# A change to a kernel

A Trainium2 kernel in raw Bass. Each change is traced through the code before it is run; then its result is given, and at the end why.

## The inputs

From the reference program:

~~~python
kernel_name = 'mk_adaln_d1_jaxref_r4_b2df3d'
~~~

The reference program's inputs, by name, type and shape:

~~~text
L0_attn_x: float32 [2, 2048, 256]
L0_attn_Wq: float32 [256, 256]
L0_attn_bq: float32 [256]
L0_attn_Aq: float32 [8, 256]
L0_attn_Bq: float32 [256, 8]
L0_attn_Wk: float32 [256, 256]
L0_attn_bk: float32 [256]
L0_attn_Ak: float32 [8, 256]
L0_attn_Bk: float32 [256, 8]
L0_attn_Wv: float32 [256, 256]
L0_attn_bv: float32 [256]
L0_attn_Av: float32 [8, 256]
L0_attn_Bv: float32 [256, 8]
L0_attn_Wo: float32 [256, 256]
L0_attn_bo: float32 [256]
L0_attn_Ao: float32 [8, 256]
L0_attn_Bo: float32 [256, 8]
L0_ffn_gate_w: float32 [8, 256]
L0_ffn_shared_gate: float32 [512, 256]
L0_ffn_shared_up: float32 [512, 256]
L0_ffn_shared_down: float32 [256, 512]
L0_ffn_r_gate: float32 [8, 512, 256]
L0_ffn_r_up: float32 [8, 512, 256]
L0_ffn_r_down: float32 [8, 256, 512]
L0_c: float32 [2, 256]
L0_wmod: float32 [256, 1536]
~~~

## The kernel

This version passes the check below. Parts that the changes do not touch are left out, as marked.

~~~python
from contextlib import ExitStack
import numpy as np
import concourse.bass as bass
from concourse import mybir
F32 = mybir.dt.float32
BF16 = mybir.dt.bfloat16
U32 = mybir.dt.uint32
ALU = mybir.AluOpType
ACT = mybir.ActivationFunctionType
AX = mybir.AxisListType
P = 128
B, S, D = 2, 2048, 256
H, DH = 16, 16
R = 8
LORA_SCALE = 2.0
F, E = 512, 8
T = B * S
HALF = D // P
FC = F // P
CH = 512
NCH = T // CH
CPB = S // CH
TPC = CH // P
NT = T // P
KT = S // P
NH = B * H
NTILE = NT + E - 1
NSLOT = NTILE * P
ZERO = 3
EPS = 1e-5
AHEAD = 2
HROWS = 4 * DH
LROWS = 2 * DH
HT = KT // 2
HS = S // 2
PAIRS = HT * CPB
LEAD = 12
UNITS = 2 * PAIRS
STACK = 16 * 8
LOWS = 16 * 6
MROWS = LOWS + 16 * 4
UQ = 2 * D // P
EARLY = 2 * CPB
SLOTS = 6
BESIDE = 8
TAGS = 4
XW = D + TAGS
RING = 3
TURN_AT = 2
NSC = 4
NX = 4
NB = 3
# ... lines 53 to 58 stand in the diff
class Region:
    def __init__(self, nc, start, end):
        self.nc, self.at, self.end = nc, start, end
    def __call__(self, name, shape, dt=F32):
        size = int(np.prod(shape[1:])) * (2 if dt == BF16 else 4)
        t = self.nc.alloc_sbuf_tensor_at(name, shape, dt, offset=self.at)
        self.at += -(-size // 32) * 32
        assert self.at <= self.end, name
        return t
class Steps:
    def __init__(self, eng, sem):
        self.eng, self.sem, self.count, self.loop = eng, sem, 0, None
    def __call__(self, ins):
        ins.then_inc(self.sem, 1)
        self.count += 1
        self.eng.wait_ge(self.sem, self.count if self.loop is None else self.loop + self.count)
    def turns(self, index, per):
        self.loop, self.first = index * per, self.count
    def close(self, trips, per):
        assert self.count == self.first + per, (self.count, self.first, per)
        self.count, self.loop = self.first + trips * per, None
class Ring:
    def __init__(self):
        self.place, self.released = {}, []
        count = {"dve": 0, "act": 0}
        for n in range(NH + 1):
            for m in range(PAIRS if n < NH else 0):
                for u in range(2):
                    self.add((n, m, u), "dve", count)
                if n and m == TURN_AT:
                    self.add((n - 1, "turned"), "act", count)
        self.add((NH - 1, "turned"), "act", count)
        self.total = count
    def add(self, what, engine, count):
        self.place[what] = len(self.released)
        count[engine] += 1
        self.released.append((engine, count[engine]))
    def bank(self, what):
        return 4 + self.place[what] % RING
    def made(self, what):
        return self.place[what] + 1
    def taken(self, what):
        return self.released[self.place[what]][1]
def buffers(name, shape, dt, region, n=2):
    return [region(f"{name}{i}", shape, dt) for i in range(n)]
def block_kernel(nc, io, out):
    with ExitStack() as ctx:
        def sem(name):
            return ctx.enter_context(nc.semaphore(name))
        ps = ctx.enter_context(nc.psum_tensor("ps", [P, 8, 512], F32))
        def scratch(name, shape, dt=F32):
            return nc.dram_tensor(name, shape, dt, kind="Internal").ap()
        qk_dram = scratch("qk_parts", (2, 3, B * D, S), BF16)
        o_dram = scratch("head_out", (NH, P, CH))
        rl_dram = scratch("inverse_sums", (NH * CPB, CH))
        n2_dram = scratch("n2_rows", (NCH, P, TPC, D))
        mod_dram = scratch("ffn_modulation", (B, 2, D))
        x1_dram = scratch("x1_rows", (NCH, P, TPC, D))
        xg_dram = scratch("biased_rows", (CPB, P, TPC, D))
        x2_dram = scratch("x2_rows", (T + P, D))
        xs_dram = scratch("sorted_in", (NSLOT, XW))
        top = nc.sbuf_usable_end // 32 * 32
        queries_at = top - NB * 2 * 2 * HS
        expert_bytes = E * 4 * (2 * HALF * F + FC * D)
        experts_at = top - expert_bytes
        held = Region(nc, -(-nc.sbuf_base // 32) * 32, experts_at)
        ident = held("ident", [P, P])
        eps = held("eps", [P, 1])
        woT = held("woT", [P, HALF, D])
        gateT = held("gateT", [P, HALF, E])
        rowmod = held("rowmod", [P, B, 4, D])
        gbo = held("gbo", [P, B, D])
        colffn = held("colffn", [P, B, 2, HALF])
        wgT = held("wgT", [P, HALF, F])
        wuT = held("wuT", [P, HALF, F])
        wdT = held("wdT", [P, FC, D])
        ones = held("ones", [P, P])
        zero_row = held("zero_row", [P, XW])
        sums = held("sums", [P, CH])
        tags = held("tags", [P, NT + 1, TAGS])
        iotas = held("iotas", [P, E + NT + NTILE])
        stage_at = held.at
        r = Region(nc, stage_at, experts_at)
        v_all = r("v_all", [P, NT, D])
        order = ((NH - 2) % NB, (NH - 3) % NB, (NH - 1) % NB)
        vs = {n: r(f"vs{n}", [P, KT, 32]) for n in order[:2]}
        k_high, k_low = {}, {}
        for n in order:
            k_high[n], k_low[n] = r(f"k_high{n}", [P, S], BF16), r(f"k_low{n}", [P, S], BF16)
        vs[order[2]] = r(f"vs{order[2]}", [P, KT, 32])
        mb = buffers("mb", [KT, 2, P], BF16, r, NB)
        head_out = r("head_out_sb", [P, CH])
        prob_at = r.at
        prob = r("prob", [P, 2, S])
        mx = buffers("mx", [P, KT, CPB], F32, r)
        mneg = r("mneg", [P, KT])
        r = Region(nc, queries_at, top)
        q_high = buffers("q_high", [P, HS], BF16, r, NB)
        q_low = buffers("q_low", [P, HS], BF16, r, NB)
        r = Region(nc, experts_at, queries_at)
        cT = r("cT", [P, HALF, B])
        cS = r("cS", [P, HALF, B])
        cB = r("cB", [P, HALF, B, P])
        wmod = r("wmod", [P, HALF, 6 * D])
        wT = r("wT", [P, 4, HALF, D])
        wqkv = r("wqkv", [P, 3, HALF, D])
        bqk = r("bqk", [P, 4])
        bqk_in = r("bqk_in", [P, 4])
        bv_row = r("bv_row", [P, D])
        bo_row = r("bo_row", [P, D])
        colmod = r("colmod", [P, 2, HALF, B])
        gtmp_at = r.at
        x_t = [v_all[:, KT + TPC * g:KT + TPC * (g + 1), :] for g in range(CPB)]
        x_t += [t[:] for t in buffers("x_t", [P, TPC, D], F32, r, CPB)]
        hT = buffers("hT", [P, HALF, CH], F32, r)
        qf = buffers("qf", [P, CH], F32, r, UQ)
        parts = buffers("parts", [P, 3, CH], BF16, r, SLOTS)
# ... lines 176 to 181 stand in the diff
        gtmp = Region(nc, gtmp_at, queries_at)("gtmp", [P, 2, B, 2, D])
        r = Region(nc, prob_at, experts_at)
        rest = buffers("rest", [P, CH], F32, r, UQ)
        adapters_at = r.at
        loA = r("loA", [R, 4, D])
        loB = r("loB", [R, 4, D])
        r = Region(nc, adapters_at, experts_at)
        hT += [r(f"hT{n}", [P, HALF, CH]) for n in range(2, CPB)]
        r = Region(nc, experts_at, top)
        rgT = r("rgT", [P, E, HALF, F])
        ruT = r("ruT", [P, E, HALF, F])
        rdT = r("rdT", [P, E, FC, D])
        late_at = experts_at - 4 * (P + NT * E)
        r = Region(nc, late_at, experts_at)
        before = r("before", [P, P])
        logits = r("logits", [P, NT, E])
        down_at = top - E * 4 * FC * D
        up_at = down_at - E * 4 * HALF * F
        r = Region(nc, up_at, down_at)
        l_in = buffers("l_in", [P, HALF, CH], F32, r, CPB)
        o_in = buffers("o_in", [P, HALF, CH], F32, r, CPB)
        xg = buffers("xg", [P, TPC, D], F32, Region(nc, down_at, queries_at), CPB)
        o_first = buffers("o_first", [P, HALF, CH], F32, Region(nc, stage_at, stage_at + 4 * KT * D), CPB)
        r = Region(nc, stage_at, late_at)
        h2T = r("h2T", [P, HALF, T])
        after_h2T = r.at
        xg += [r(f"xg{g}", [P, TPC, D]) for g in range(CPB, NCH)]
        n2 = buffers("n2", [P, TPC, D], F32, r, NN2)
        after_n2 = r.at
        sgate = buffers("sgate", [P, CH], F32, r)
        hid = [r("hid0", [P, FC, CH])]
        onehot = r("onehot", [P, NT, E])
        ra = r("ra", [P, NT, E])
        rb = r("rb", [P, NT, E])
        rt = r("rt", [P, NT, E])
        rmax = r("rmax", [P, NT])
        rix = r("rix", [P, NT])
        slot = r("slot", [P, NT], U32)
        cmp8 = r("cmp8", [P, E, NT])
        segs = r("segs", [P, 4, E])
        tcmp = r("tcmp", [P, NTILE, E])
        tile_f = r("tile_f", [P, NTILE])
        tile_e = r("tile_e", [P, NTILE], U32)
        cix = buffers("cix", [P, 1], U32, r, NX)
        stats2 = buffers("stats2", [P, TPC, 6], F32, r)
        mv2 = r("mv2", [P, NCH, TPC, 2])
        std2 = r("std2", [P, NCH, TPC])
        shift2 = r("shift2", [P, NCH, TPC])
        xs = [r("xs0", [P, XW])]
        eout = buffers("eout", [P, D], F32, Region(nc, after_n2, after_n2 + 2 * 4 * CH), NX)
        r = Region(nc, after_h2T, after_n2)
        xr = buffers("xr", [P, TPC, D], F32, r)
        hid.append(r("hid1", [P, FC, CH]))
        ymod = r("ymod", [P, TPC, D])
        sc_x = buffers("sc_x", [P, XW], F32, r, NSC)
        xs += [r(f"xs{n}", [P, XW]) for n in range(1, NX)]
        r = Region(nc, stage_at, after_h2T)
        xsT = buffers("xsT", [P, HALF, P], F32, r)
        esig = buffers("esig", [P, FC, P], F32, r)
        ehT = buffers("ehT", [P, FC, P], F32, r)
        x2_in = buffers("x2_in", [P, D], F32, r, NX)
        gsel = buffers("gsel", [P, D], F32, r)
        gate_w = buffers("gate_w", [P, HALF, F], F32, r)
        up_w = buffers("up_w", [P, HALF, F], F32, r)
        block = ctx.enter_context(nc.Block())
        s_chain = {e: sem(f"chain_{e}") for e in ("dve", "pool")}
        s_hold = sem("s_hold")
        s_eps = sem("s_eps")
        s_adapters = sem("s_adapters")
        s_const = sem("s_const")
        s_bv = sem("s_bv")
        s_wT = sem("s_wT")
        s_wT_late = sem("s_wT_late")
        s_wmod = sem("s_wmod")
# ... lines 256 to 261 stand in the diff
        s_weff = sem("s_weff")
        s_mrow = sem("s_mrow")
        s_mcol = sem("s_mcol")
        s_colmod = sem("s_colmod")
        s_mod = sem("s_mod")
        s_gates = sem("s_gates")
        s_x = [sem(f"s_xload{g}") for g in range(NCH)]
        s_var = sem("s_var")
        s_std = sem("s_std")
        s_norm = sem("s_norm")
        s_xn_free = sem("s_xn_free")
        s_hT = sem("s_hT")
        s_unit = sem("s_unit")
        s_qbank_free = sem("s_qbank_free")
        s_rest = sem("s_rest")
        s_mid = sem("s_mid")
        s_qf_free = sem("s_qf_free")
        s_parts = [sem(f"s_parts{o}") for o in range(SLOTS)]
        s_v = sem("s_v")
        s_vbank_free = sem("s_vbank_free")
        s_stack = [sem(f"s_stack{p}") for p in range(NB)]
        s_stack_first = sem("s_stack_first")
        s_rows = sem("s_rows")
        s_ones = sem("s_ones")
        s_vs = sem("s_vs")
        s_max = sem("s_max")
        s_ring = sem("s_ring")
        s_turned = sem("s_turned")
        s_mb = sem("s_mb")
        s_neg = sem("s_neg")
        s_mrows = [sem(f"s_mrows{p}") for p in range(NB)]
        s_score = sem("s_score")
        s_exp_free = sem("s_exp_free")
        s_prob_free = sem("s_prob_free")
        s_head = sem("s_head")
        s_hstore = sem("s_hstore")
        s_expert = sem("s_expert")
        s_expert_late = sem("s_expert_late")
        s_zero = sem("s_zero")
        s_sums = sem("s_sums")
        s_rl = sem("s_rl")
        s_rlst = sem("s_rlst")
        s_wo = sem("s_wo")
        s_modst = sem("s_modst")
        s_colffn = sem("s_colffn")
        s_xin = sem("s_xin")
        s_xb = sem("s_xb")
        s_xgst = sem("s_xgst")
        s_xg = sem("s_xg")
        s_oin = sem("s_oin")
        s_on = sem("s_on")
        s_olast = [sem(f"s_olast{c}") for c in range(CPB)]
        s_onlast = sem("s_onlast")
        s_op = sem("s_op")
        s_x1 = sem("s_x1")
        s_x1st = sem("s_x1st")
        s_var2 = sem("s_var2")
        s_std2 = sem("s_std2")
        s_shift2 = sem("s_shift2")
        s_n2 = sem("s_n2")
        s_n2st = [sem(f"s_n2st{u}") for u in range(NN2)]
        s_n2T = sem("s_n2T")
        s_h2T = sem("s_h2T")
        s_lgp = sem("s_lgp")
        s_lg = sem("s_lg")
        s_before = sem("s_before")
        s_oh = sem("s_oh")
        s_rank = sem("s_rank")
        s_route = sem("s_route")
        s_sig = sem("s_sig")
        s_scaled = sem("s_scaled")
        s_shifted = sem("s_shifted")
        s_scx = [sem(f"s_scx{u}") for u in range(NSC)]
        s_scat = [sem(f"s_scat{u}") for u in range(NSC)]
        s_xr = [sem(f"s_xr{u}") for u in range(2)]
        s_gu = sem("s_gu")
        s_silu = sem("s_silu")
        s_gu_free = sem("s_gu_free")
        s_y = sem("s_y")
        s_x2 = sem("s_x2")
        s_x2st = [sem(f"s_x2st{u}") for u in range(2)]
        s_xs = [sem(f"s_xs{u}") for u in range(NX)]
        s_xsc = sem("s_xsc")
        s_xs_free = sem("s_xs_free")
        s_xsT = sem("s_xsT")
        s_egate = sem("s_egate")
        s_eup = sem("s_eup")
        s_esig = sem("s_esig")
        s_ehT = sem("s_ehT")
        s_gate_w = sem("s_gate_w")
        s_up_w = sem("s_up_w")
        s_ey = sem("s_ey")
        s_eout = sem("s_eout")
        s_sel = sem("s_sel")
        s_ix = sem("s_ix")
        s_x2in = [sem(f"s_x2in{u}") for u in range(NX)]
        s_out = sem("s_out")
        s_ost = [sem(f"s_ost{u}") for u in range(NX)]
# ... lines 360 to 366 stand in the diff
        rows = lambda dram, t, n: dram[bass.ds(t * P, n * P), :].rearrange("(t p) d -> p t d", p=P)
        def root(act, g, n=1):
            act.wait_ge(s_var, g + n)
            act.activation(std[:, g:g + n, :], mv[:, g:g + n, :, 1], ACT.Sqrt, bias=eps[:, 0:1]).then_inc(s_std, n)
        def moments(dve, step, g):
            dve.wait_ge(s_x[g], 16)
            for t in range(TPC):
                st = dve.bn_stats(stats[g % 2][:, t, :], x_t[g][:, t, :])
            step(st)
            hold(dve)
            for t in range(TPC):
                a = dve.bn_aggr(mv[:, g, t, :], stats[g % 2][:, t, :])
            a.then_inc(s_var, 1)
        def normalize(dve, step, g):
            dve.wait_ge(s_std, g + 1)
            step(dve.reciprocal(std[:, g, :], std[:, g, :]))
            for t in range(TPC):
                a = dve.tensor_scalar(x_t[g][:, t, :], x_t[g][:, t, :], mv[:, g, t, 0:1], std[:, g, t:t + 1],
                                      ALU.subtract, ALU.mult)
            a.then_inc(s_norm, 1)
        def load_rows(eng, g):
            eng.dma_start(x_t[g], rows(io["x"], g * TPC, TPC)).then_inc(s_x[g], 16)
        def parts_stored(eng, units):
# ... lines 390 to 395 stand in the diff
                sp.dma_start(dst[:], src).then_inc(s_const, 16)
            sp.dma_start(wT[:, 0:2], io["wT"][:, 0:2]).then_inc(s_wT, 16)
            load_rows(sp, 1)
            load_rows(sp, 2)
            sp.dma_start(wT[:, 2:4], io["wT"][:, 2:4]).then_inc(s_wT_late, 16)
            load_rows(sp, 3)
            dst, src = first_loads[-1]
            sp.dma_start(dst[:], src).then_inc(s_bv, 16)
            for g in range(CPB, NCH):
                load_rows(sp, g)
            sp.dma_start(wmod[:, :, 512:], io["wmod"][:, :, 512:]).then_inc(s_wrow, 16)
        def setup_scalar(act):
# ... lines 408 to 416 stand in the diff
        def adapt(pe, first):
            for m in range(first, first + 2):
                for k in range(HALF):
                    mm = pe.matmul(ps[:, 4 + m, k * D:(k + 1) * D], loA[:, m, k * P:(k + 1) * P], loB[:, m, :],
                                   start=True, stop=True)
            mm.then_inc(s_lora, 1)
        def turn_chunk(pe, g):
            pe.wait_ge(s_norm, g + 1)
            wait(pe, s_hT, g)
            for k in range(HALF):
                for t in range(TPC):
# ... lines 428 to 436 stand in the diff
                for k in range(HALF):
# ... lines 438 to 445 stand in the diff
                for m in range(first, first + 2):
                    dst = wqkv[:, m] if m < 3 else woT[:]
                    w = dve.scalar_tensor_tensor(dst.rearrange("p k d -> p (k d)"), ps[:, 4 + m, :], LORA_SCALE,
                                                 wT[:, m].rearrange("p k d -> p (k d)"), ALU.mult, ALU.add)
                w.then_inc(s_weff, 1)
            step(dve.memset(eps[:], EPS))
            dve.memset(ones[:], 1.0)
            step(dve.memset(zero_row[:, 0:D], 0.0))
# ... lines 454 to 470 stand in the diff
            effective(2)
            dve.wait_ge(s_csilu, 1)
            dve.tensor_copy(cB[:], cS[:].unsqueeze(3).to_broadcast([P, HALF, B, P])).then_inc(s_crow, 1)
        def scale_modulation(pool, step):
            pool.wait_ge(s_mod, 4)
            step(pool.tensor_scalar(rowmod[:, :, 2, :], rowmod[:, :, 2, :], 1.0, None, ALU.add))
        def gate(pool, step, v):
            g, mag, sign = rowmod[:, :, v, :], gtmp[:, 0, :, v // 3, :], gtmp[:, 1, :, v // 3, :]
            step(pool.tensor_scalar(sign, g, 0.0, 2.0, ALU.is_ge, ALU.mult))
            step(pool.tensor_scalar(sign, sign, -1.0, None, ALU.add))
            step(pool.tensor_tensor(mag, sign, g, ALU.mult))
            step(pool.tensor_scalar(mag, mag, 0.25, None, ALU.max))
            step(pool.tensor_tensor(g, sign, mag, ALU.mult))
        def gate_bias(pool):
            pool.tensor_tensor(gbo[:], rowmod[:, :, 0, :], bo_row[:].unsqueeze(1).to_broadcast([P, B, D]),
                               ALU.mult).then_inc(s_gates, 1)
            pool.wait_ge(s_gates, 1)
        def project_sync(sp):
            def store(g, *which):
                for o in which:
                    n, half = unit(g, o), o % 2
                    sp.wait_ge(s_qf_free, UQ + n + 1)
                    dst = qk_dram[o // 2].rearrange("s (b c) t -> c s b t", b=B)
                    b, j = g // CPB, g % CPB
                    sp.dma_start(dst[half * P:(half + 1) * P, :, b:b + 1, j * CH:(j + 1) * CH].squeeze(2),
                                 parts[n % SLOTS][:]).then_inc(s_parts[n % SLOTS], 16)
            for g in range(CPB):
                store(g, 0, 2)
            parts_stored(sp, EARLY)
            stack_high(sp, (0, 0), 0)
            store(0, 1)
            store(0, 3)
            stack_low(sp, (0, 0), 0)
            store(1, 1)
            stack_low(sp, (0, 0), 1)
            store(1, 3)
            stack_high(sp, (0, 1), 0)
            store(2, 1)
            stack_high(sp, (0, 1), 1)
            store(2, 3)
            stack_low(sp, (0, 1), 0)
            store(3, 1)
            stack_low(sp, (0, 1), 1)
            store(3, 3)
            for dst, src in late_loads:
                sp.dma_start(dst[:], src).then_inc(s_late, 16)
            for g in range(CPB, NCH - 1):
                store(g, *range(UQ))
            store(NCH - 1, 0, 1)
            maxima(sp, (0, 0))
            store(NCH - 1, 2, 3)
        def project_tensor(pe):
            pe.sem_inc(s_v, 1)
            def qk(g, o, pair=None):
                n = unit(g, o)
                pe.wait_ge(s_qbank_free, n + 1)
                for k in range(HALF):
                    if k and pair is not None:
                        max_pair(pe, (0, 0), pair)
                    mm = pe.matmul(ps[:, 2 + n % 2, :], wqkv[:, o // 2, k, (o % 2) * P:(o % 2 + 1) * P],
                                   hT[g % CPB][:, k, :], start=(k == 0), stop=(k == 1))
                mm.then_inc(s_unit, 1)
            def modulation(c):
                wait(pe, s_mod, c - 1)
                for k in range(HALF):
                    mm = pe.matmul(ps[:, c % 2, :], cB[:, k, c // 2, :],
                                   wmod[:, k, (c % 2 + 1) * 512:(c % 2 + 2) * 512], start=(k == 0), stop=(k == 1))
                mm.then_inc(s_mrow, 1)
            def v(g, half):
                pe.wait_ge(s_vbank_free, 2 * g + half + 1)
                for c in range(2):
                    t = 2 * half + c
                    for k in range(HALF):
                        mm = pe.matmul(ps[:, 7, c * D:(c + 1) * D], hT[g % CPB][:, k, t * P:(t + 1) * P],
                                       wqkv[:, 2, k, :], start=(k == 0), stop=(k == 1))
# ... lines 546 to 556 stand in the diff
                    turn_chunk(pe, CPB)
                for i in range(2):
                    qk(g, 1 + 2 * i)
                    v(g, i)
            for g in range(CPB, NCH - 1):
                turn_chunk(pe, g + 1)
                pe.wait_ge(s_hT, g + 1)
                for i in range(2):
                    m = 10 * (g - CPB) + 5 * i
                    qk(g, 2 * i, m)
                    max_pair(pe, (0, 0), m + 1)
                    qk(g, 2 * i + 1, m + 2)
                    max_pair(pe, (0, 0), m + 3)
                    v(g, i)
                    max_pair(pe, (0, 0), m + 4)
            g = NCH - 1
            pe.wait_ge(s_hT, NCH)
            pe.wait_ge(s_crow, 1)
            pe.wait_ge(s_wrow, 16)
            qk(g, 0)
            max_pair(pe, (0, 0), PAIRS - 2)
            modulation(0)
            max_pair(pe, (0, 0), PAIRS - 1)
            qk(g, 1)
            max_pair(pe, (0, 1), 0)
            v(g, 0)
            max_pair(pe, (0, 1), 1)
            modulation(1)
            max_pair(pe, (0, 1), 2)
            turn_maxima(pe, (0, 0))
            qk(g, 2)
            max_pair(pe, (0, 1), 3)
            modulation(2)
            max_pair(pe, (0, 1), 4)
            qk(g, 3)
            max_pair(pe, (0, 1), 5)
            v(g, 1)
            max_pair(pe, (0, 1), 6)
            modulation(3)
            max_pair(pe, (0, 1), 7)
        def project_scalar(act):
            act.sem_inc(s_qbank_free, AHEAD)
            for o in range(SLOTS):
                act.sem_inc(s_parts[o], 16)
            act.wait_ge(s_colmod, 1)
            def modulate(g):
                act.wait_ge(s_xn_free, g + 1)
                wait(act, s_v, 1 + 2 * (g - CPB + 1))
                b = g // CPB
                for k in range(HALF):
                    a = act.activation(hT[g % CPB][:, k, :], ps[:, k, :], ACT.Identity,
                                       bias=colmod[:, 0, k, b:b + 1], scale=colmod[:, 1, k, b:b + 1])
                a.then_inc(s_hT, 1)
            def take(g, o):
                n = unit(g, o)
                slot, bank, scale = n % UQ, 2 + n % 2, 0.25 if o < 2 else 1.0
                act.wait_ge(s_unit, n + 1)
                act.wait_ge(s_qf_free, n + 1)
                act.activation(qf[slot][:], ps[:, bank, :], ACT.Identity, bias=bqk[:, o:o + 1], scale=scale)
                act.wait_ge(s_parts[n % SLOTS], 16 * (n // SLOTS + 1))
                act.activation(parts[n % SLOTS][:, 0, :], ps[:, bank, :], ACT.Identity, bias=bqk[:, o:o + 1],
                               scale=scale).then_inc(s_qbank_free, 1)
            def take_modulation(c):
                act.wait_ge(s_mrow, c + 1)
                act.copy(rowmod[:].rearrange("p b v d -> p (b v d)")[:, c * 512:(c + 1) * 512],
                         ps[:, c % 2, :]).then_inc(s_mod, 1)
            def middle(n):
                act.wait_ge(s_rest, n + 1)
# ... lines 625 to 639 stand in the diff
            root(act, CPB, NCH - CPB)
            for g in range(CPB):
                if g == CPB - 1:
                    modulate(CPB)
                take(g, 1)
                if g:
                    middle(unit(g - 1, 3))
                take(g, 3)
                middle(unit(g, 1))
                if g == 0:
                    parts_stored(act, EARLY)
                    stack_high(act, (0, 0), 1, s_stack_first)
            for g in range(CPB, NCH - 1):
                modulate(g + 1)
                for o in range(UQ):
                    take(g, o)
                    middle(unit(g, o) - 1)
            for o in range(UQ):
                take(NCH - 1, o)
                middle(unit(NCH - 1, o) - 1)
                take_modulation(o)
                if o == 1:
                    take_turned(act, 0)
            middle(UQ * NCH - 1)
        V_AFTER = {10 * (g - CPB) + 5 * i + 3: (g, i) for g in range(CPB, NCH - 1) for i in range(2)}
        def project_vector(dve, step):
            dve.sem_inc(s_vbank_free, 1)
            def v(g, half):
                dve.wait_ge(s_v, 2 * g + half + 2)
                dve.tensor_tensor(v_all[:, TPC * g + 2 * half:TPC * g + 2 * half + 2, :],
                                  ps[:, 7, :].rearrange("p (c d) -> p c d", d=D),
                                  bv_row[:].unsqueeze(1).to_broadcast([P, 2, D]), ALU.add).then_inc(s_vbank_free, 1)
            for g in range(CPB, NCH):
                moments(dve, step, g)
            dve.wait_ge(s_bv, 16)
            for g in range(2):
                v(g, 0)
                normalize(dve, step, CPB + 2 * g)
                v(g, 1)
                normalize(dve, step, CPB + 2 * g + 1)
            for g in range(2, CPB):
                v(g, 0)
                v(g, 1)
            for m in range(PAIRS):
                reduce_pair(dve, (0, 0), m)
                if m in V_AFTER:
                    v(*V_AFTER[m])
            for m in range(BESIDE):
                reduce_pair(dve, (0, 1), m)
                if m == 0:
                    negate(dve, 0)
                    v(NCH - 1, 0)
                if m == 5:
                    v(NCH - 1, 1)
        def fill_ones(pool, step, p):
            for u in range(2):
                step(pool.memset(k_low[p][u * HROWS + LROWS:u * HROWS + LROWS + 2, :], 1.0))
        def project_gpsimd(pool, step):
            pool.sem_inc(s_qf_free, UQ)
            for p in range(NB):
                pool.sem_inc(s_mrows[p], 64)
                step(pool.memset(vs[p][:], 0.0))
                step(pool.memset(vs[p][:, :, DH:DH + 1], 1.0))
            fill_ones(pool, step, 0)
            pool.sem_inc(s_rows, 1)
            def remainder(n):
                pool.wait_ge(s_qbank_free, AHEAD + n + 1)
                pool.tensor_tensor(rest[n % UQ][:], qf[n % UQ][:], parts[n % SLOTS][:, 0, :],
                                   ALU.subtract).then_inc(s_rest, 1)
            def last_part(n):
                pool.wait_ge(s_mid, n + 1)
                pool.tensor_tensor(parts[n % SLOTS][:, 2, :], rest[n % UQ][:], parts[n % SLOTS][:, 1, :],
                                   ALU.subtract).then_inc(s_qf_free, 1)
            remainder(0)
            for n in range(1, EARLY):
                remainder(n)
                last_part(n - 1)
            last_part(EARLY - 1)
            for n in range(EARLY, UQ * NCH):
                remainder(n)
# ... lines 720 to 753 left out
        def stack_high(eng, h, u, done=None):
# ... lines 755 to 757 left out
            for part in range(2):
                at = slice(u * HROWS + part * LROWS, u * HROWS + (part + 1) * LROWS)
                eng.dma_start(q_high[p][at, :], q_parts[0:2, mine, u * HS:(u + 1) * HS]).then_inc(done, 16)
                eng.dma_start(k_high[p][at, :], k_parts[part:part + 1].to_broadcast([2, B * D, S])[:, mine, :]
# ... lines 762 to 783 left out
        def attend_sync(sp):
# ... lines 785 to 796 left out
            def prepare(n):
# ... lines 798 to 800 left out
                if n == X_AT:
                    sp.wait_ge(s_modst, 16)
                    for b in range(B):
# ... lines 804 to 806 left out
                    for c in range(CPB):
                        sp.dma_start(xg[c][:], rows(io["x"], (CPB + c) * TPC, TPC)).then_inc(s_xin, 16)
# ... lines 809 to 812 left out
                if n == XB_AT + 1:
                    sp.wait_ge(s_xgst, 16 * CPB)
                    for c in range(CPB):
                        sp.dma_start(xg[c][:], rows(io["x"], c * TPC, TPC)).then_inc(s_xin, 16)
# ... lines 817 to 842 left out
            for dst, name in ((wgT, "wgT"), (wuT, "wuT"), (wdT, "wdT")):
                sp.dma_start(dst[:], io[name]).then_inc(s_shared, 16)
# ... lines 845 to 867 left out
        def turn_maxima(pe, h):
# ... lines 869 to 871 left out
            pe.transpose(ps[0:KT, ring.bank(what), 0:P], mneg[:, :], ident[:]).then_inc(s_max, 1)
# ... lines 873 to 952 left out
        def attend_scalar(act):
            act.sem_inc(s_exp_free, AHEAD)
            act.sem_inc(s_hstore, 16)
            act.activation(std[:, 0, 0:1], eps[:, 0:1], ACT.Exp)
# ... lines 957 to 985 left out
        def attend_gpsimd(pool, step):
            pool.wait_ge(s_late, 16 * len(late_loads))
            pool.tensor_copy(zero_row[:, D:XW], tags[:, NT, :]).then_inc(s_ones, 1)
# ... lines 989 to 991 left out
            def zero(piece):
                pool.dma_start(padded[:, bass.ds(piece * ZERO, ZERO), :],
                               zero_row[:].unsqueeze(1).to_broadcast([P, ZERO, XW])).then_inc(s_zero, 16)
# ... lines 995 to 1000 left out
            def following(n):
# ... lines 1002 to 1004 left out
                if i < E and u == 0:
                    pool.dma_start(rgT[:, bass.ds(i, 1)], io["rgT"][:, bass.ds(i, 1)]).then_inc(s_expert, 16)
# ... lines 1007 to 1014 left out
            pool.dma_start(x2_dram[T:T + P, :], zero_row[:, 0:D]).then_inc(s_zero, 16)
# ... lines 1016 to 1021 left out
            for b in reversed(range(B)):
                pool.tensor_tensor((woT, woT1)[b][:], woT[:], rowmod[:, b, 0, :].unsqueeze(1).to_broadcast(
                    [P, HALF, D]), ALU.mult).then_inc(s_wo, 1)
                pool.wait_ge(s_wo, B - b)
# ... lines 1026 to 1051 left out
        def merge_sync(sp):
# ... lines 1053 to 1076 left out
            sp.dma_start(before[:], io["before"]).then_inc(s_before, 16)
# ... lines 1078 to 1083 left out
            for e in range(E):
                sp.dma_start(ruT[:, e:e + 1], io["ruT"][:, e:e + 1]).then_inc(s_expert_late, 16)
            for e in range(E):
                sp.dma_start(rdT[:, e:e + 1], io["rdT"][:, e:e + 1]).then_inc(s_expert_late, 16)
# ... lines 1088 to 1102 left out
        def route_ranks(pe):
            pe.wait_ge(s_before, 16)
            pe.wait_ge(s_oh, 1)
            for k, counted in enumerate((before, ones)):
# ... lines 1107 to 1110 left out
        def merge_tensor(pe):
            pe.wait_ge(s_late, 16 * len(late_loads))
            pe.wait_ge(s_wo, B)
# ... lines 1114 to 1126 left out
            def turn(g):
                pe.wait_ge(s_n2, g + 1)
                wait(pe, s_h2T, g)
                for k in range(HALF):
                    for t in range(TPC):
                        mm = pe.transpose(ps[:, 2 + k, t * P:(t + 1) * P], n2[g % NN2][:, t, k * P:(k + 1) * P],
                                          ident[:])
# ... lines 1134 to 1202 left out
        def merge_scalar(act):
            act.sem_inc(s_lg, 1)
            def root2(g):
                act.wait_ge(s_var2, g + 1)
                act.activation(std2[:, g, :], mv2[:, g, :, 1], ACT.Sqrt, bias=eps[:, 0:1]).then_inc(s_std2, 1)
# ... lines 1208 to 1214 left out
            def take(g):
                act.wait_ge(s_n2T, g + 1)
                b = g // CPB
                for k in range(HALF):
                    a = act.activation(h2T[:, k, g * CH:(g + 1) * CH], ps[:, 2 + k, :], ACT.Identity,
                                       bias=colffn[:, b, 0, k:k + 1], scale=colffn[:, b, 1, k:k + 1])
                a.then_inc(s_h2T, 1)
# ... lines 1222 to 1225 left out
            act.activation(std[:, 0, 0:1], eps[:, 0:1], ACT.Sqrt)
            act.wait_ge(s_colffn, 16 * 4 * B)
# ... lines 1228 to 1231 left out
            take(0)
            root2(2)
            normalize2(2)
            take(1)
# ... lines 1236 to 1238 left out
            for g in range(4, NCH):
                take(g - 2)
# ... lines 1241 to 1244 left out
            take(6)
            take_logits(5)
            shared_silu(act, 0, 1)
            take(7)
# ... lines 1249 to 1380 left out
        def shared_silu(act, g, fc):
            act.wait_ge(s_gu, FC * g + fc + 1)
            act.wait_ge(s_gu_free, FC * g + fc + 1)
            act.activation(sgate[fc % 2][:], ps[:, GATE_BANK[fc % 2], :], ACT.Silu).then_inc(s_silu, 1)
# ... lines 1385 to 1389 left out
        def shared_vector(dve, step):
# ... lines 1391 to 1410 left out
            residual(NCH - 2, 0, NCH // 2 - 1, B - 1)
            return lambda: residual(NCH - 1, 1, NCH // 2 - 1, B - 1)
# ... lines 1413 to 1418 left out
        def turns(eng, turn, lead, step=None):
# ... lines 1420 to 1447 left out
        def routed_tensor(pe):
            pe.wait_ge(s_expert, 16 * E)
            pe.wait_ge(s_expert_late, 32 * E)
            def turn_in(k):
                pe.wait_ge(s_xsc, tnum(k) + 1)
                wait(pe, s_xsT, tnum(k))
                for c in range(HALF):
                    mm = pe.transpose(ps[:, 0, c * P:(c + 1) * P], xs[tbuf(k)][:, c * P:(c + 1) * P], ident[:])
# ... lines 1456 to 1495 left out
        def routed_scalar(act):
            def silu(k):
# ... lines 1498 to 1500 left out
                act.activation(esig[u][:].rearrange("p c n -> p (c n)"), ps[:, egate_bank(k), :],
                               ACT.Silu).then_inc(s_esig, 1)
# ... lines 1503 to 1518 left out
        def routed_vector(dve, step, last_residual):
# ... lines 1520 to 1545 left out
            def take(k):
                dve.wait_ge(s_ey, tnum(k) + 1)
                dve.wait_ge(s_sel, tnum(k) + 1)
                dve.wait_ge(s_ix, tnum(k) + 1)
                dve.tensor_tensor(eout[tbuf(k)][:], ps[:, 6 + pair(k), 0:D], gsel[pair(k)][:],
                                  ALU.mult).then_inc(s_eout, 1)
# ... lines 1552 to 1556 left out
            def turn(k):
# ... lines 1558 to 1567 left out
                if this:
                    take(this)
# ... lines 1570 to 1639 left out
def laid_out(a):
# ... lines 1641 to 1648 left out
    return {
        "x": at("x").reshape(T, D),
        "cT": a["L0_c"].T.reshape(HALF, P, B).transpose(1, 0, 2),
        "wmod": a["L0_wmod"].reshape(HALF, P, 6 * D).transpose(1, 0, 2),
        "loA": np.stack([at("A" + n) for n in names], 1),
        "loB": np.stack([at("B" + n).T for n in names], 1),
# ... lines 1655 to 1665 left out
        "ident": np.eye(P, dtype=np.float32),
        "before": np.triu(np.ones((P, P), np.float32), 1),
# ... lines 1668 to 1671 left out
def kernel(**inputs):
# ... lines 1673 to 1675 left out
    arrays, io = {}, {}
    for name, a in laid_out({k: np.asarray(v) for k, v in inputs.items()}).items():
        a = np.ascontiguousarray(a)
        arrays["in_" + name] = a
        io[name] = nc.dram_tensor("in_" + name, a.shape, mybir.dt.from_np(a.dtype), kind="ExternalInput").ap()
    out = nc.dram_tensor("out", (T + P, D), F32, kind="ExternalOutput").ap()
    block_kernel(nc, io, out)
    got = run_bass_kernel_spmd(nc, [arrays], core_ids=[0]).results[0]["out"]
    return got[:T].reshape(B, S, D)
~~~

## The check

Each version is built for the chip and then run in the instruction-level simulator with its race detector on. The run must end, and the outputs must be finite and agree with the reference within bounds. A version can fail by a data race, a semaphore race, a deadlock, NaN or inf, wrong values, a read of memory that it has not written, or a refusal by the build. The simulator fills memory that was never written with NaN and refuses most reads of bytes that still belong to an earlier tile. The race detector takes semaphore waits and drains, with what follows from them, as order. Queue order serves between TensorE's matmuls and transposes, except in the row-tile case below; on another engine it does not order a compute instruction's write after an earlier compute instruction's read, whatever the distance. It also counts as data races, when nothing orders them, two engines on one PSUM bank and 32-partition quadrant, reads included; two matmuls from different row tiles of one tiling mode into one bank and quadrant; and two Pool instructions in which different Q7 cores both read or both write the same 16 partitions, the cores being counted from each operand's start partition. A wait on an engine's compute instruction covers its earlier compute instructions. Most reads of SBUF or PSUM bytes last written under another tensor's name are refused, padding included.

## Change 1, to the kernel above

~~~diff
--- before.py
+++ after.py
@@ -53,6 +53,7 @@
 NN2 = 3
 X_AT, XB_AT = 2, 4
 FIRST_AT, NEXT_AT = 17, 24
+WARM = 5
 def wait(eng, semaphore, n):
     if not isinstance(n, int) or n > 0:
         eng.wait_ge(semaphore, n)
@@ -176,6 +177,7 @@
         stats = buffers("stats", [P, TPC, 6], F32, r)
         mv = r("mv", [P, NCH, TPC, 2])
         std = r("std", [P, NCH, TPC])
+        junk = r("junk", [P, 2])
         r = Region(nc, r.at, queries_at)
         turned_sb = r("turned_sb", [KT, P])
         woT1 = r("woT1", [P, HALF, D])
@@ -256,6 +258,7 @@
         s_wrow = sem("s_wrow")
         s_late = sem("s_late")
         s_shared = sem("s_shared")
+        s_cT = sem("s_cT")
         s_csilu = sem("s_csilu")
         s_crow = sem("s_crow")
         s_lora = sem("s_lora")
@@ -360,7 +363,7 @@
         def hold(eng):
             eng.sem_inc(s_hold, 1)
         adapters = [(loA, io["loA"]), (loB, io["loB"])]
-        first_loads = [(cT, io["cT"]), (ident, io["ident"]),
+        first_loads = [(ident, io["ident"]),
                        (bqk_in, io["bqk"]), (bv_row, io["bv"].partition_broadcast(P))]
         late_loads = [(bo_row, io["bo"].partition_broadcast(P)), (gateT, io["gateT"]), (tags, io["tags"]),
                       (iotas, io["iotas"])]
@@ -390,6 +393,7 @@
             for slot in range(SLOTS):
                 eng.wait_ge(s_parts[slot], 16 * ((units - slot + SLOTS - 1) // SLOTS + 1))
         def setup_sync(sp):
+            sp.dma_start(cT[:], io["cT"]).then_inc(s_cT, 16)
             for dst, src in adapters:
                 sp.dma_start(dst[:], src).then_inc(s_adapters, 16)
             for dst, src in first_loads[:-1]:
@@ -408,9 +412,11 @@
             load_rows(act, 0)
             act.dma_start(wmod[:, :, 0:512], io["wmod"][:, :, 0:512]).then_inc(s_wmod, 16)
             act.wait_ge(s_eps, 1)
+            act.activation(junk[:, 0:1], eps[:, 0:1], ACT.Silu)
+            act.wait_ge(s_cT, 16)
+            act.activation(cS[:], cT[:], ACT.Silu).then_inc(s_csilu, 1)
+            act.activation(junk[:, 1:2], eps[:, 0:1], ACT.Sqrt)
             root(act, 0)
-            act.wait_ge(s_const, 16 * (len(first_loads) - 1))
-            act.activation(cS[:], cT[:], ACT.Silu).then_inc(s_csilu, 1)
             root(act, 1)
         def unit(g, o):
             return 2 * g + o // 2 if g < CPB and o % 2 == 0 else EARLY + 2 * g + o // 2 if g < CPB else UQ * g + o
@@ -428,9 +434,11 @@
                     mm = pe.transpose(ps[:, k, t * P:(t + 1) * P], x_t[g][:, t, k * P:(k + 1) * P], ident[:])
             mm.then_inc(s_xn_free, 1)
         def setup_tensor(pe):
+            pe.wait_ge(s_eps, 1)
+            for n in range(WARM):
+                pe.matmul(ps[:, 3, 0:D], ones[:], zero_row[:, 0:D], start=True, stop=True)
             pe.wait_ge(s_adapters, 16 * len(adapters))
             adapt(pe, 0)
-            pe.wait_ge(s_const, 16 * (len(first_loads) - 1))
             pe.wait_ge(s_wmod, 16)
             pe.wait_ge(s_csilu, 1)
             for v in range(2 * HALF):
@@ -438,8 +446,8 @@
                     mm = pe.matmul(ps[:, 2, v * B:(v + 1) * B], wmod[:, k, v * P:(v + 1) * P], cS[:, k, :],
                                    start=(k == 0), stop=(k == 1))
             mm.then_inc(s_mcol, 1)
+            pe.wait_ge(s_const, 16 * (len(first_loads) - 1))
             turn_chunk(pe, 0)
-            adapt(pe, 2)
         def setup_vector(dve, step):
             def effective(first):
                 dve.wait_ge(s_lora, first // 2 + 1)
@@ -454,17 +462,15 @@
             dve.sem_inc(s_eps, 1)
             moments(dve, step, 0)
             normalize(dve, step, 0)
+            dve.wait_ge(s_wT, 16)
+            effective(0)
+            dve.wait_ge(s_mcol, 1)
+            step(dve.tensor_copy(colmod[:].rearrange("p v k b -> p (v k b)"), ps[:, 2, 0:2 * HALF * B]))
             dve.wait_ge(s_const, 16 * (len(first_loads) - 1))
             dve.tensor_scalar(bqk[:, 0:2], bqk_in[:, 0:2], 0.25, None, ALU.mult)
             dve.tensor_copy(bqk[:, 2:4], bqk_in[:, 2:4])
-            dve.wait_ge(s_wT, 16)
-            effective(0)
-            moments(dve, step, 1)
-            dve.wait_ge(s_mcol, 1)
-            step(dve.tensor_copy(colmod[:].rearrange("p v k b -> p (v k b)"), ps[:, 2, 0:2 * HALF * B]))
             dve.tensor_scalar(colmod[:, 1], colmod[:, 1], 1.0, None, ALU.add).then_inc(s_colmod, 1)
-            normalize(dve, step, 1)
-            for g in range(2, CPB):
+            for g in range(1, CPB):
                 moments(dve, step, g)
                 normalize(dve, step, g)
             dve.wait_ge(s_wT_late, 16)
@@ -546,11 +552,13 @@
                 mm.then_inc(s_v, 1)
             pe.wait_ge(s_weff, 1)
             for g in range(CPB):
+                pe.wait_ge(s_hT, g + 1)
+                qk(g, 0)
                 if g + 1 < CPB:
                     turn_chunk(pe, g + 1)
-                pe.wait_ge(s_hT, g + 1)
-                qk(g, 0)
                 qk(g, 2)
+                if g == 0:
+                    adapt(pe, 2)
             pe.wait_ge(s_weff, 2)
             for g in range(CPB):
                 if g == CPB - 1:
@@ -625,15 +633,13 @@
                 act.copy(parts[n % SLOTS][:, 1, :], rest[n % UQ][:]).then_inc(s_mid, 1)
             modulate(0)
             for g in range(CPB):
-                if not g:
-                    root(act, 2)
+                if g < 2:
+                    root(act, 2 + g)
+                take(g, 0)
                 if g + 1 < CPB:
                     modulate(g + 1)
-                take(g, 0)
                 if g:
                     middle(2 * g - 1)
-                else:
-                    root(act, 3)
                 take(g, 2)
                 middle(2 * g)
             middle(EARLY - 1)
~~~

### Trace

1. The diff in order.
 - `WARM = 5` is a constant.
 - `junk [P,2]` is added after `std`, which shifts `turned_sb` and `woT1`.
 - `s_cT` is a new semaphore.
 - `first_loads` loses cT, and SP now loads cT first.
 - ACT setup gets two junk activations, and cS moves ahead of `root(act, 0)`.
 - PE setup gets five matmuls into bank 3. The s_const wait moves down to `turn_chunk(pe, 0)`. `adapt(pe, 2)` leaves.
 - DVE setup puts effective(0) and the colmod copy before the s_const wait and before moments(1).
 - The PE projection runs `qk(g, 0)` before `turn_chunk(g+1)`, with `adapt(pe, 2)` after `qk(0, 2)` (banks 6, 7).
 - ACT takes (g,0) before modulate(g+1), and root(3) moves to g=1.

2. Space, in bytes from `experts_at`. expert_bytes = 8·4·(2048+1024) = 98304 and the queries take 12288, so the limit is 86016. The sum up to gtmp_at is 32+32+2048+12288+8192+6144+32+32+1024+1024+32 = 30880. x_t adds 16384 (47264), hT 8192 (55456), qf 8192 (63648), parts 6·3072 (82080), stats 192, mv 256, std 128 (82656). junk adds 32 (82688), turned_sb 512 (83200), woT1 2048 (85248). That leaves 768 free.

3. Do the shifted buffers touch something new? xg sits at 65536..81920, below junk. rdT covers 65536..98304, and covered the old places too. junk is never read. Its ACT writes precede many semaphored ACT compute instructions, and a wait on any of those covers them. The listed semaphores come to about 150.

4. Warm matmuls: who writes `ones` and `zero_row`? DVE runs `dve.memset(ones[:], 1.0)`, then `step(dve.memset(zero_row[:, 0:D], 0.0))`, whose wait covers the ones memset. Only then comes `dve.sem_inc(s_eps, 1)`, and PE waits `s_eps` 1. The columns read, 0:D, are exactly those written. Pool's later copy touches D:XW only. The output has 256 fp32 columns in one bank, which is legal. Bank 3 is next written by unit 1 with start=True on the same engine, and no other engine reads it before that unit's s_unit.

5. cT and cS. The SP load increments s_cT to 16; ACT waits 16, computes cS, and increments s_csilu. Both junk activations read eps after the s_eps wait and write separate columns. The column matmuls need wmod (s_wmod), cS (s_csilu) and no ident. `turn_chunk(pe, 0)` reads ident after s_const 16·2 = 32, and exactly ident and bqk_in increment it. DVE reads bqk_in after the same 32. bv_row has s_bv.

6. Setup progress. DVE moments(0) gives s_var 1. ACT root(0) needs cS first, and cS depends on a DMA and on s_eps. s_std 1 releases normalize(0), giving s_norm 1. effective(0) needs s_lora 1 from adapt(0), which PE issues after s_adapters. s_mcol needs s_csilu, already earlier on ACT. colmod follows, giving s_colmod 1, then moments(1) gives s_var 2. ACT's root(1) waits 2 and needs nothing later. No cycle shows here.

7. colmod and bqk. `step(dve.tensor_copy(colmod...` orders the copy before the in-place add. The bqk writes precede the add that increments s_colmod, so ACT's wait on it covers them. Could qk(0,0) hit bank 2 while DVE copies colmod out? PE waits `s_hT` 1 first; that comes from modulate(0), behind `act.wait_ge(s_colmod, 1)`. The copy is finished by then.

8. The stats buffers alternate by g%2. moments(2) rewrites stats[0] after bn_aggr(0). normalize(0) waited s_std 1, which ACT made after s_var 1, so the read is complete. moments(3) on stats[1] follows normalize(1)'s wait for s_std 2 in the same way. moments(4) follows normalize(2)'s wait for 3.

9. Projection, g=0.
 - ACT: modulate(0) (s_xn_free 1), root(2) waits s_var 3, take unit 0, modulate(1), take unit 1, middle(0).
 - PE: s_hT 1, qk unit 0 (qbank_free 1, AHEAD gives 2), turn_chunk(1) waits s_norm 2 and s_hT 1, qk unit 1 (needs 2), adapt(2).
 - DVE: normalize(1) needs s_std 2 from setup; moments(2) gives s_var 3; normalize(2) needs root(2).
 root(2) waits on DVE's moments(2), which needs only normalize(1) and its row load, so this closes.

10. g=1. root(3) waits s_var 4, from moments(3) after normalize(2) (s_std 3, given). PE waits s_hT 2, from modulate(1) in trip 0, and runs unit 2 with qbank_free 3 from take unit 0. turn_chunk(2) waits s_norm 3. ACT takes unit 2, then modulate(2) waits s_xn_free 3, then middle(1). Pool's remainder(1) needs qbank_free 4, from take unit 1, and last_part(0) needs s_mid 1 from trip 0. All are available.

11. g=2 and g=3. Unit 4 waits qf_free 5, from last_part(0). turn_chunk(3) needs s_norm 4, with s_std 4 from root(3) in trip 1. modulate(3) follows on s_xn_free 4. At g=3, unit 6 uses parts slot 0 and waits 32, which the store of unit 0 supplies once s_qf_free reaches 5. middle(5), take unit 7 and middle(6) end the loop, and middle(7) follows it. Banks 0 and 1 are rewritten only behind `wait(pe, s_hT, g)`.

12. The moved adapt(2) is the place with an alias: `hT += [r(f"hT{n}"...` starts at adapters_at, so hT2 lies on loA and hT3 on loB, 4096 bytes each. Could modulate(2) overwrite loA while adapt(2) still reads? modulate(2) runs only after `act.wait_ge(s_xn_free, g + 1)` with 3. That increment sits on the last transpose of turn_chunk(2), which PE issues after qk(1,0), behind adapt(2). Per the Trainium skill's TensorE page, matmuls complete in program order, and the check counts a wait on a compute instruction as covering its engine's earlier compute instructions. The alias is safe. hT1 lies elsewhere.

13. Banks 6 and 7 written by adapt(2): nothing used them earlier. DVE's effective(2) waits s_lora 2, then increments s_weff to 2. PE waits `s_weff, 2` before v writes bank 7. DVE reaches effective(2) after normalize(3), which needs no s_weff 2, so there is no cycle. effective(0) read banks 4 and 5, separate from these. For the PSUM collision rule the skill keys on bank and quadrant; each cross-engine reuse above has a semaphore.

14. Values. qk(g,0) and qk(g,2) use wqkv 0 and 1, made by effective(0) at s_weff 1. wqkv 2 and woT wait for s_weff 2. Arithmetic is unchanged, and eps in Silu and Sqrt is finite.

15. Weighing: no fault was found. The riskiest access is modulate(2) writing hT2 over loA after the delayed adapt(2), closed by the s_xn_free wait for 3. Next is bank 2 between the colmod copy and qk(0,0), closed by s_hT 1. The forecast is that the version passes.

Verdict before the run: it passes the check (chance of passing: 93 in 100).

### Result

The version passed the check. It also gave the right result on a Trainium2 chip.

## Why change 1 passed

A near version read memory that it had not written, or went out of bounds:

~~~text
RuntimeError: Attempt to read data for sbuf tensor loA_127 (id: 84) accessed memory that's potentially conflicting with
  - hT2_129 (line 65, 
~~~

From that version to this one:

~~~diff
--- before.py
+++ after.py
@@ -558,5 +558,6 @@
                     turn_chunk(pe, g + 1)
                 qk(g, 2)
-            adapt(pe, 2)
+                if g == 0:
+                    adapt(pe, 2)
             pe.wait_ge(s_weff, 2)
             for g in range(CPB):
~~~

The riskiest spot is the reuse of the adapter bytes. `r = Region(nc, adapters_at, experts_at)` puts `hT2` on `loA` and `hT3` on `loB`, 4096 bytes each. Before the change, `adapt(pe, 2)` ran at the end of `setup_tensor`, ahead of the transposes that release `modulate(2)` and `modulate(3)`. Now it runs inside the first projection loop.

It stays right because `if g == 0:` places `adapt(pe, 2)` at the end of trip 0. `modulate(2)` is the first writer of `hT2`, and it waits `act.wait_ge(s_xn_free, g + 1)`, value 3. That increment comes from the last transpose of `turn_chunk(pe, 2)`, which PE issues in trip 1. The TensorE page has matmuls complete in program order, and the check's rule says a wait on an engine's compute instruction covers its earlier compute instructions. So the reads of `loA` and `loB` are over before either is overwritten.

The near version differs only in calling `adapt(pe, 2)` after the loop. By then `turn_chunk` 2 and 3 had released the writes of `hT2` and `hT3`. Its message names exactly the first pair: a read of `loA` conflicting with `hT2`. The deciding rule is the check's own: most reads of bytes last written under another tensor's name are refused. The reused bytes come from the code.

The trace in hindsight. Step 12 decided it: it found `hT2` on `loA` and closed the pair with the `s_xn_free` wait for 3. The recount agrees: 85248 of 86016 bytes, 768 free; about 150 semaphores; unit 2 waits `s_qbank_free` 3, and unit 4 waits `s_qf_free` 5. Step 3 rests partly on left-out lines, since most uses of the shifted `turned_sb` and `woT1` are not printed. The pass settles for the simulator the doubts over that shift, the progress of the reordered loops and the bank reuse in steps 7 and 13. The separate chip run gave the right result.

To carry over. When a change delays compute reads of a buffer whose bytes a later buffer reuses, find the first writer of the later buffer and check that the wait in front of it covers the moved reads, as one met only by a compute instruction issued behind them on their engine does.
